# Rework of the first image's start-up: pooling split across engines, hidden layer in two activations, first base moved to ScalarE, TensorE warm-up matmuls

A Trainium2 kernel in raw Bass, reviewed for correctness before it was run.

## The reference

~~~python
import numpy as np
import jax
import jax.numpy as jnp
def _softmax(x, axis=-1):
    return jax.nn.softmax(x, axis=axis)
def _gelu(x):
    return jax.nn.gelu(x, approximate=True)
def _silu(x):
    return jax.nn.silu(x)
def _sigmoid(x):
    return jax.nn.sigmoid(x)
def _layernorm(x, axis=-1, eps=1e-05):
    m = jnp.mean(x, axis=axis, keepdims=True)
    v = jnp.var(x, axis=axis, keepdims=True)
    return (x - m) / jnp.sqrt(v + eps)
def _scatter_add(tgt, idx, src, axis=0):
    return tgt.at[idx].add(src)
def _segment_sum(src, seg, n):
    return jax.ops.segment_sum(src, seg, n)
kernel_name = 'mk_conv_seq_d2_conv_nchw192_r2_a106ce'
def setup_inputs(seed: int=0):
    np.random.seed(seed)
    _w = jnp.asarray
    def _rec_inputs():
        import jax
        import jax.numpy as jnp
        _gk = jax.random.key(seed)
        x = -4.65e-05 + 0.9999 * jax.random.normal(jax.random.fold_in(_gk, 1), (4, 96, 128, 128), jnp.float32)
        return x
    x = _rec_inputs()
    def _L0_conv_setup():
        import jax, jax.numpy as jnp
        import numpy as np
        DIM = 96
        K = 3
        RED = 4
        B, H, W = (4, 128, 128)
        EPS = 1e-05
        def _make_mask():
            m = np.ones((DIM, 1, K, K), np.float32)
            m[:, :, K // 2, K // 2:] = 0.0
            m[:, :, K // 2 + 1:] = 0.0
            return jnp.asarray(m)
        MASK = _make_mask()
        key = jax.random.key(seed)
        ks = jax.random.split(key, 4)
        r = DIM // RED
        return {'x': jax.random.normal(ks[0], (B, DIM, H, W), jnp.float32), 'w1': jax.random.normal(ks[1], (r, DIM), jnp.float32) * 0.05, 'gamma': jnp.ones((r,), jnp.float32), 'beta': jnp.zeros((r,), jnp.float32), 'running_mean': jnp.zeros((r,), jnp.float32), 'running_var': jnp.ones((r,), jnp.float32), 'w2': jax.random.normal(ks[2], (DIM * K * K, r), jnp.float32) * 0.05, 'b2': jnp.zeros((DIM * K * K,), jnp.float32), 'bias': jnp.zeros((DIM,), jnp.float32)}
    _L0_conv_all = _L0_conv_setup()
    _L0_conv_in = {k: v for k, v in _L0_conv_all.items() if k in ('w1', 'gamma', 'beta', 'running_mean', 'running_var', 'w2', 'b2', 'bias')}
    del _L0_conv_all
    def _L1_conv_setup():
        import jax, jax.numpy as jnp
        import numpy as np
        REPARAM_OFFSET = 2.0 ** (-18)
        PEDESTAL = REPARAM_OFFSET ** 2
        BETA_MIN = 1e-06
        BOUND_BETA = (BETA_MIN + PEDESTAL) ** 0.5
        BOUND_GAMMA = PEDESTAL ** 0.5
        INVERSE = False
        def _nn_init(v):
            return jnp.sqrt(jnp.maximum(v + PEDESTAL, PEDESTAL))
        def _nn_reparam(v, bound):
            return jnp.square(jnp.maximum(v, bound)) - PEDESTAL
        key = jax.random.key(seed)
        N, C, H, W = (4, 96, 128, 128)
        x = jax.random.normal(key, (N, C, H, W), dtype=jnp.float32)
        beta = _nn_init(jnp.ones((C,), dtype=jnp.float32))
        gamma = _nn_init(0.1 * jnp.eye(C, dtype=jnp.float32))
        return {'x': x, 'beta': beta, 'gamma': gamma}
    _L1_conv_all = _L1_conv_setup()
    _L1_conv_in = {k: v for k, v in _L1_conv_all.items() if k in ('beta', 'gamma')}
    del _L1_conv_all
    return {'x': x, 'L0_conv_w1': _L0_conv_in['w1'], 'L0_conv_gamma': _L0_conv_in['gamma'], 'L0_conv_beta': _L0_conv_in['beta'], 'L0_conv_running_mean': _L0_conv_in['running_mean'], 'L0_conv_running_var': _L0_conv_in['running_var'], 'L0_conv_w2': _L0_conv_in['w2'], 'L0_conv_b2': _L0_conv_in['b2'], 'L0_conv_bias': _L0_conv_in['bias'], 'L1_conv_beta': _L1_conv_in['beta'], 'L1_conv_gamma': _L1_conv_in['gamma']}
def reference(x, L0_conv_w1, L0_conv_gamma, L0_conv_beta, L0_conv_running_mean, L0_conv_running_var, L0_conv_w2, L0_conv_b2, L0_conv_bias, L1_conv_beta, L1_conv_gamma):
    import jax
    import jax.numpy as jnp
    def _L0_conv_ref(x, w1, gamma, beta, running_mean, running_var, w2, b2, bias):
        import jax, jax.numpy as jnp
        import numpy as np
        DIM = 96
        K = 3
        RED = 4
        B, H, W = (4, 128, 128)
        EPS = 1e-05
        def _make_mask():
            m = np.ones((DIM, 1, K, K), np.float32)
            m[:, :, K // 2, K // 2:] = 0.0
            m[:, :, K // 2 + 1:] = 0.0
            return jnp.asarray(m)
        MASK = _make_mask()
        b, c, h, w = x.shape
        pooled = x.mean(axis=(2, 3))
        t = pooled @ w1.T
        t = gamma * (t - running_mean) * jax.lax.rsqrt(running_var + EPS) + beta
        t = jax.nn.relu(t)
        wt = t @ w2.T + b2
        wt = wt.reshape(b * DIM, 1, K, K) * jnp.tile(MASK, (b, 1, 1, 1))
        out = jax.lax.conv_general_dilated(x.reshape(1, b * c, h, w), wt, window_strides=(1, 1), padding=((1, 1), (1, 1)), feature_group_count=b * DIM, dimension_numbers=('NCHW', 'OIHW', 'NCHW'))
        out = out + jnp.tile(bias, (b,))[None, :, None, None]
        return out.reshape(b, c, h, w)
    def _L1_conv_ref(x, beta, gamma):
        import jax, jax.numpy as jnp
        import numpy as np
        REPARAM_OFFSET = 2.0 ** (-18)
        PEDESTAL = REPARAM_OFFSET ** 2
        BETA_MIN = 1e-06
        BOUND_BETA = (BETA_MIN + PEDESTAL) ** 0.5
        BOUND_GAMMA = PEDESTAL ** 0.5
        INVERSE = False
        def _nn_init(v):
            return jnp.sqrt(jnp.maximum(v + PEDESTAL, PEDESTAL))
        def _nn_reparam(v, bound):
            return jnp.square(jnp.maximum(v, bound)) - PEDESTAL
        beta_eff = _nn_reparam(beta, BOUND_BETA)
        gamma_eff = _nn_reparam(gamma, BOUND_GAMMA)
        x2 = x * x
        denom_sq = jnp.einsum('nchw,ic->nihw', x2, gamma_eff)
        denom_sq = denom_sq + beta_eff[None, :, None, None]
        norm = jnp.sqrt(denom_sq) if INVERSE else jax.lax.rsqrt(denom_sq)
        return x * norm
    def _gn(v, G=32, eps=1e-05):
        B_, C_, H_, W_ = v.shape
        g = v.reshape(B_, G, C_ // G, H_, W_)
        m = jnp.mean(g, axis=(2, 3, 4), keepdims=True)
        s = jnp.var(g, axis=(2, 3, 4), keepdims=True)
        return ((g - m) / jnp.sqrt(s + eps)).reshape(v.shape)
    def _ln_c(v, eps=1e-06):
        m = jnp.mean(v, axis=1, keepdims=True)
        s = jnp.var(v, axis=1, keepdims=True)
        return (v - m) / jnp.sqrt(s + eps)
    def _ln_t(v, eps=1e-05):
        m = jnp.mean(v, axis=-1, keepdims=True)
        s = jnp.var(v, axis=-1, keepdims=True)
        return (v - m) / jnp.sqrt(s + eps)
    def _to_tokens(v):
        B_, C_, H_, W_ = v.shape
        return v.reshape(B_, C_, H_ * W_).transpose(0, 2, 1)
    def _from_tokens(t, like):
        B_, C_, H_, W_ = like.shape
        return t.transpose(0, 2, 1).reshape(B_, C_, H_, W_)
    x = _L0_conv_ref(x, L0_conv_w1, L0_conv_gamma, L0_conv_beta, L0_conv_running_mean, L0_conv_running_var, L0_conv_w2, L0_conv_b2, L0_conv_bias)
    x = _L1_conv_ref(x, L1_conv_beta, L1_conv_gamma)
    return x
_drawn_inputs = setup_inputs
def setup_inputs(seed=0):
    import zlib
    import numpy as np
    out = dict(_drawn_inputs(seed))
    spreads = {'L0_conv_gamma': (1.0, 0.6),
     'L0_conv_beta': (0.0, 0.1),
     'L0_conv_running_mean': (0.0, 0.1),
     'L0_conv_running_var': (1.0, 0.6),
     'L0_conv_b2': (0.0, 0.1),
     'L0_conv_bias': (0.0, 0.1),
     'L1_conv_beta': (1.0, 0.2)}
    factors = {'L0_conv_w1': 8.0, 'L1_conv_gamma': 5.155}
    for name, (base, spread) in spreads.items():
        noise = np.random.default_rng([zlib.crc32(name.encode()), seed]).standard_normal(out[name].shape)
        drawn = base * np.exp(spread * noise) if base else spread * noise
        out[name] = jnp.asarray(drawn.astype(out[name].dtype))
    for name, factor in factors.items():
        out[name] = (out[name] * factor).astype(out[name].dtype)
    return out
~~~

## The kernel before

This version passed the check below.

~~~python
from contextlib import ExitStack
import numpy as np
import concourse.bass as bass
from concourse import mybir
F32 = mybir.dt.float32
BF16 = mybir.dt.bfloat16
ALU = mybir.AluOpType
ACT = mybir.ActivationFunctionType
AX = mybir.AxisListType
BN_EPS = 1e-5
OFFSET = 2.0 ** -18
PEDESTAL = OFFSET ** 2
BETA_BOUND = (1e-6 + PEDESTAL) ** 0.5
GAMMA_BOUND = PEDESTAL ** 0.5
def steps(text):
    return tuple((w.rstrip("0123456789"), int(w[len(w.rstrip("0123456789")):] or 0)) for w in text.split())
ACT_STEPS = tuple(map(steps, (
    "rsqrt0 square2 base rsqrt1 rsqrt2 ahead0 pool2 rsqrt3 ahead1 pool3",
    "rsqrt0 square2 base rsqrt1 rsqrt2 ahead0 pool4 rsqrt3 ahead1 pool5",
    "rsqrt0 square2 base rsqrt1 rsqrt2 hidden taps ahead0 rsqrt3 ahead1",
    "rsqrt0 square2 base rsqrt1 rsqrt2 ahead0 pool0 rsqrt3 ahead1 pool1")))
PE_STEPS = tuple(map(steps, (
    "den0 den1 den2 next den3 after",
    "den0 den1 den2 next den3 after",
    "den0 den1 den2 hidden next taps den3 after",
    "den0 den1 den2 next den3 after")))
SP_STEPS = tuple(map(steps, (
    "store0 move0 store1 move1 store2 move2 late5 store3",
    "store0 move0 store1 move1 load0 store2 move2 load1 store3",
    "store0 move0 store1 move1 load2 store2 move2 store3",
    "store0 move0 store1 move1 load3 store2 move2 load4 store3")))
POOL_STEPS = tuple(map(steps, (
    "scale0 square3 scale1 scale2 scale3",
    "scale0 square3 scale1 scale2 scale3",
    "scale0 square3 scale1 scale2 scale3",
    "scale0 square3 scale1 scale2 scale3")))
PACK = (("w1", 72), ("w2", 384), ("bias", 3), ("bn", 4), ("beta", 1), ("gamma", 96))
SLOTS = 3
QUARTERS = 4
UP_LEFT, UP, UP_RIGHT, LEFT = range(4)
TAPS = 4
TAP_AT = {UP_LEFT: (0, 0), UP: (0, 1), UP_RIGHT: (0, 2), LEFT: (1, 0)}
def conv_gdn(nc, x, par, biasrow, out):
    B, C, H, W = x.shape
    QR = H // QUARTERS
    CD = C // SLOTS
    P = C + CD
    ROWS, COLS = QR + 1, W + 1
    UR = 8
    UNITS = QR // UR
    N = UR * W
    BANK = 512
    G = P // TAPS
    BIAS_PARTS = 3
    CUT = QR // 2
    PIECES = [(h, s) for h in range(2) for s in range(SLOTS)]
    ACT_SLOT, PE_SLOTS = 1, (0, 2)
    CONVS = UNITS * SLOTS
    NORMS = UNITS * QUARTERS
    assert P == 128 and N % BANK == 0 and UNITS % 2 == 0
    ctx = ExitStack()
    with ctx:
        def sb(name, shape, dt=F32):
            return ctx.enter_context(nc.sbuf_tensor(name, shape, dt))
        def sem(name):
            return ctx.enter_context(nc.semaphore(name))
        ximg = sb("ximg", [P, 2, SLOTS, ROWS * COLS])
        y = sb("y", [P, 2, SLOTS, N])
        yd = sb("yd", [C, 2, N])
        sq = sb("sq", [C, QUARTERS, N])
        norm = sb("norm", [C, QUARTERS, N])
        pool_out = sb("pool_out", [P, 2, (QR - CUT + 1) * COLS], BF16)
        part = sb("part", [P, len(PIECES)])
        taps = sb("taps", [P, 2 * SLOTS * TAPS])
        diag = sb("diag", [P, 2, SLOTS, P])
        ident = sb("ident", [P, P])
        hid = sb("hid", [P, TAPS])
        bnw = sb("bnw", [P, 5])
        beta_e = sb("beta_e", [C, 1])
        gam_e = sb("gam_e", [C, C])
        par_s = sb("par_s", [P, par.shape[1]])
        w1r = sb("w1r", [P, SLOTS, TAPS, G])
        bias_f = sb("bias_f", [BIAS_PARTS * 32, 2, SLOTS * P])
        bias_b = sb("bias_b", [BIAS_PARTS * 32, SLOTS * P], BF16)
        bias_p = sb("bias_p", [BIAS_PARTS * 32, SLOTS, P], BF16)
        ones = sb("ones", [BIAS_PARTS * 32, BANK], BF16)
        at = 0
        cols = {}
        for name, n in PACK:
            cols[name] = par_s[:, at:at + n]
            at += n
        w1_s = cols["w1"].rearrange("p (s r) -> p s r", s=SLOTS)
        w2_s = cols["w2"].rearrange("p (s m) -> p s m", s=SLOTS)
        bias_s, bnp, beta_s, gam_s = cols["bias"], cols["bn"], cols["beta"][0:C], cols["gamma"][0:C]
        R = w1_s.shape[2]
        warm = sb("warm", [P, 1])
        acc = ctx.enter_context(nc.psum_tensor("acc", [P, 2, N], F32))
        den = ctx.enter_context(nc.psum_tensor("den", [P, 2, N], F32))
        hid_ps = den[:, 1, 0:1]
        taps_ps = den[:, 1, BANK:BANK + SLOTS * TAPS]
        par_loaded = sem("par_loaded")
        x_loaded = [sem(f"x_loaded{i}") for i in range(len(PIECES))]
        pads_zeroed = sem("pads_zeroed")
        ones_set = sem("ones_set")
        setup = sem("setup")
        setup_own = sem("setup_own")
        bn_root = sem("bn_root")
        consts_ready = sem("consts_ready")
        pooled_act = sem("pooled_act")
        pooled_dve = sem("pooled_dve")
        hid_summed = sem("hid_summed")
        hid_ready = sem("hid_ready")
        taps_summed = sem("taps_summed")
        taps_ready = sem("taps_ready")
        diag_ready = sem("diag_ready")
        ident_ready = sem("ident_ready")
        ident_zeroed = sem("ident_zeroed")
        bias_zeroed = sem("bias_zeroed")
        bias_loaded = sem("bias_loaded")
        bias_split = sem("bias_split")
        based_act = sem("based_act")
        based_pe = sem("based_pe")
        tap_added = sem("tap_added")
        convolved = sem("convolved")
        d_moved = [sem(f"d_moved{i}") for i in range(2)]
        squared = sem("squared")
        squared_d = sem("squared_d")
        summed = sem("summed")
        normed = sem("normed")
        warmed = sem("warmed")
        scaled = sem("scaled")
        stored = [sem(f"stored{g}") for g in range(QUARTERS)]
        def conv_no(b, u, s):
            return b * CONVS + (u * SLOTS + s)
        def norm_no(b, u, g):
            return b * NORMS + (u * QUARTERS + g)
        def unit_no(b, u):
            return b * UNITS + u
        def act_bases(b, u):
            return unit_no(b, u) + 1
        def pe_bases(b, u, s):
            return unit_no(b, u) * len(PE_SLOTS) + PE_SLOTS.index(s) + 1
        def above_zero(n):
            return not isinstance(n, int) or n > 0
        def img(b):
            if isinstance(b, int):
                return ximg[:, b % 2]
            return ximg[:, bass.ds(b % 2, 1)].rearrange("p o s n -> p (o s) n")
        def img_rows(b, s):
            return img(b)[:, s, :].rearrange("p (r c) -> p r c", c=COLS)
        def tap_in(b, u, s, tap):
            r, c = TAP_AT[tap]
            at = (r + u * UR) * COLS + c
            return img(b)[:, s, at:at + UR * COLS].rearrange("p (r c) -> p r c", c=COLS)[:, :, 0:W]
        def tap_w(b, s, tap):
            at = s * TAPS + tap
            if isinstance(b, int):
                at += (b % 2) * SLOTS * TAPS
                return taps[:, at:at + 1]
            return taps[:, bass.ds((b % 2) * (SLOTS * TAPS) + at, 1)]
        def piece_rows(h):
            return (0, CUT) if h == 0 else (CUT, ROWS)
        def in_rows(ap):
            return ap.rearrange("p (r c) -> p r c", c=W)
        def quarter(u, g):
            return y[0:C, u % 2, g] if g < SLOTS else yd[:, u % 2]
        def out_rows(b, u, g):
            r = g * QR + u * UR
            if isinstance(b, int):
                return out[b, :, r:r + UR, :].rearrange("c r w -> c (r w)")
            return out[bass.ds(b, 1), :, r:r + UR, :].rearrange("o c r w -> (o c) (r w)")
        def load_piece(sp, b, i):
            h, s = PIECES[i]
            r0, r1 = piece_rows(h)
            src = x[b] if isinstance(b, int) else x[bass.ds(b, 1)].rearrange("o c h w -> (o c) h w")
            top = max(r0, 1) if s == 0 else r0
            a = s * QR - 1
            sp.dma_start(img_rows(b, s)[0:C, top:r1, 1:COLS], src[:, a + top:a + r1, :]).then_inc(x_loaded[i], 16)
            a = SLOTS * QR - 1
            sp.dma_start(img_rows(b, s)[C:P, r0:r1, 1:COLS],
                         src[s * CD:(s + 1) * CD, a + r0:a + r1, :]).then_inc(x_loaded[i], 16)
        def move_d(sp, b, u, s):
            sp.wait_ge(convolved, conv_no(b, u, s) + 1)
            sp.dma_start(yd[s * CD:(s + 1) * CD, u % 2], y[C:P, u % 2, s]).then_inc(d_moved[u % 2], 16)
        def store(sp, b, u, g):
            sp.wait_ge(scaled, norm_no(b, u, g) + 1)
            sp.dma_start(out_rows(b, u, g), norm[:, g]).then_inc(stored[g], 16)
        def load_next(sp, b, i):
            h, s = PIECES[i]
            sp.wait_ge(convolved, conv_no(b, 2 * h + 1, s) + 1)
            sp.wait_ge(x_loaded[i], 32 * (b + 2))
            load_piece(sp, b + 2, i)
        def sp_unit(sp, b, u):
            nb, nu = (b, u + 1) if u < UNITS - 1 else (b + 1, 0)
            for what, g in SP_STEPS[u]:
                if what == "store":
                    store(sp, b, u, g)
                elif what == "move" and nb < B:
                    move_d(sp, nb, nu, g)
                elif what in ("load", "late"):
                    lb = b - 1 if what == "late" else b
                    if 0 <= lb < B - 2:
                        load_next(sp, lb, g)
        def pool_on_act(act, b, i, k):
            h, s = PIECES[i]
            r0, r1 = piece_rows(h)
            r0 = max(r0, 1)
            act.wait_ge(x_loaded[i], 32 * (b + 1))
            src = img(b)[:, s, r0 * COLS:r1 * COLS]
            n = k if isinstance(b, int) and b == 0 else (b - 1) * len(PIECES) + ACT_POOLS + k
            if above_zero(n - 1):
                act.wait_ge(pooled_act, n - 1)
            nc.scalar.activation(pool_out[:, k % 2, 0:(r1 - r0) * COLS], src, ACT.Copy,
                                 accum_out=part[:, i:i + 1]).then_inc(pooled_act, 1)
        def hidden(act, b):
            act.wait_ge(hid_summed, b + 1)
            for t in range(TAPS):
                rows = slice(t * G, (t + 1) * G)
                ins = nc.scalar.activation(hid[rows, t:t + 1], hid_ps[rows], ACT.Relu, bias=bnw[rows, 1:2], scale=bnw[rows, 0:1])
            ins.then_inc(hid_ready, 1)
        def read_taps(act, b):
            act.wait_ge(taps_summed, b + 1)
            if isinstance(b, int):
                dst = taps[:, (b % 2) * SLOTS * TAPS:(b % 2 + 1) * SLOTS * TAPS]
            else:
                dst = taps[:, bass.ds((b % 2) * (SLOTS * TAPS), SLOTS * TAPS)]
            nc.scalar.copy(dst, taps_ps).then_inc(taps_ready, 1)
            act.wait_ge(taps_ready, b + 1)
            for s in PE_SLOTS:
                dst = diag[:, b % 2, s] if isinstance(b, int) else diag[:, bass.ds(b % 2, 1), s].rearrange("p o m -> p (o m)")
                nc.scalar.activation(dst, ident[:, :], ACT.Copy, scale=tap_w(b, s, UP)).then_inc(diag_ready, 1)
        def base(act, b, u, s):
            n = conv_no(b, u, s)
            if above_zero(n - 1):
                act.wait_ge(tap_added, 2 * n - 2)
            nc.scalar.activation(in_rows(acc[:, n_parity(u, s)]), tap_in(b, u, s, UP), ACT.Identity,
                                 bias=bias_s[:, s:s + 1], scale=tap_w(b, s, UP)).then_inc(based_act, 1)
        def n_parity(u, s):
            return (u * SLOTS + s) % 2
        def square(act, b, u, g):
            if above_zero(unit_no(b, u)):
                act.wait_ge(summed, norm_no(b, u, g) - QUARTERS + 1)
            act.wait_ge(convolved, conv_no(b, u, g) + 1)
            nc.scalar.activation(sq[:, g], quarter(u, g), ACT.Square).then_inc(squared, 1)
        def d_count(b, u):
            return (b * (UNITS // 2) + (u // 2 + 1)) * (16 * SLOTS)
        def rsqrt(act, b, u, g):
            act.wait_ge(summed, norm_no(b, u, g) + 1)
            if above_zero(unit_no(b, u)):
                act.wait_ge(stored[g], unit_no(b, u) * 16)
            nc.scalar.activation(norm[:, g], den[0:C, g % 2], ACT.Abs_reciprocal_sqrt,
                                 bias=beta_e[:, 0:1]).then_inc(normed, 1)
        def act_unit(act, b, u, last, pools):
            nb, nu = (b, u + 1) if u < UNITS - 1 else (b + 1, 0)
            conv = not (last and u == UNITS - 1)
            for what, g in ACT_STEPS[u]:
                if what == "ahead" and conv:
                    square(act, nb, nu, g)
                elif what == "square":
                    square(act, b, u, g)
                elif what == "rsqrt":
                    rsqrt(act, b, u, g)
                elif what == "base" and conv:
                    base(act, nb, nu, ACT_SLOT)
                elif what == "pool" and pools:
                    pool_on_act(act, b + 2 if u == UNITS - 1 else b + 1, g, g)
                elif last:
                    continue
                elif what == "hidden":
                    hidden(act, b + 1)
                elif what == "taps":
                    read_taps(act, b + 1)
        def hidden_sums(pe, b):
            if b == 0:
                pe.wait_ge(pooled_dve, DVE_POOLS)
                pe.wait_ge(pooled_act, ACT_POOLS)
            else:
                pe.wait_ge(pooled_act, ACT_POOLS + b * len(PIECES))
                pe.wait_ge(normed, norm_no(b - 1, TAPS_UNIT, 1) + 1)
            for i, (h, s) in enumerate(PIECES):
                ins = nc.tensor.matmul(hid_ps, w1r[:, s].rearrange("p t g -> p (t g)"), part[:, i:i + 1],
                                       start=i == 0, stop=i == len(PIECES) - 1)
            ins.then_inc(hid_summed, 1)
        def tap_sums(pe, b):
            pe.wait_ge(hid_ready, b + 1)
            for s in range(SLOTS):
                at = BANK + s * TAPS
                ins = nc.tensor.matmul(den[:, 1, at:at + TAPS], w2_s[:, s], hid[:, :], start=True, stop=True)
            ins.then_inc(taps_summed, 1)
        def base_on_pe(pe, b, u, s):
            n = conv_no(b, u, s)
            pe.wait_ge(diag_ready, b * len(PE_SLOTS) + PE_SLOTS.index(s) + 1)
            if above_zero(n - 1):
                pe.wait_ge(tap_added, 2 * n - 2)
            rows = BANK // W
            src = tap_in(b, u, s, UP)
            for j in range(N // BANK):
                dst = acc[:, n_parity(u, s), j * BANK:(j + 1) * BANK]
                nc.tensor.matmul(dst, diag[:, b % 2, s], src[:, j * rows:(j + 1) * rows], start=True, stop=False)
                ins = nc.tensor.matmul(dst, bias_p[:, s], ones[:, :], start=False, stop=True)
            ins.then_inc(based_pe, 1)
        def denominators(pe, b, u, g, last=False):
            n = norm_no(b, u, g)
            if g < SLOTS:
                pe.wait_ge(squared, unit_no(b, u) * SLOTS + g + 1)
            else:
                pe.wait_ge(squared_d, unit_no(b, u) + 1)
            if above_zero(n - 1):
                pe.wait_ge(normed, n - 1)
            if not last and (u, g) == (TAPS_UNIT, 3):
                pe.wait_ge(taps_ready, b + 2)
            if n == 1:
                pe.wait_ge(taps_ready, 1)
            for j in range(0, N, BANK):
                ins = nc.tensor.matmul(den[0:C, g % 2, j:j + BANK], gam_e[:, :], sq[:, g, j:j + BANK], start=True, stop=True)
            ins.then_inc(summed, 1)
        def pe_unit(pe, b, u, last):
            nb, nu = (b, u + 1) if u < UNITS - 1 else (b + 1, 0)
            fb, fu = (nb, nu + 1) if nu < UNITS - 1 else (nb + 1, 0)
            for what, g in PE_STEPS[u]:
                if what == "den":
                    denominators(pe, b, u, g, last)
                elif what == "hidden" and not last:
                    hidden_sums(pe, b + 1)
                elif what == "taps" and not last:
                    tap_sums(pe, b + 1)
                elif what == "next" and nb < B:
                    base_on_pe(pe, nb, nu, PE_SLOTS[1])
                elif what == "after" and fb < B:
                    base_on_pe(pe, fb, fu, PE_SLOTS[0])
        def n_scaled(b, u, s):
            return norm_no(b, u, s) - 2 * QUARTERS + 1
        def sums(b, u, s):
            return in_rows(acc[:, n_parity(u, s)])
        def blocks_y(u, s):
            return in_rows(y[:, u % 2, s])
        def tap_up_left(dve, b, u, s):
            if s == ACT_SLOT:
                dve.wait_ge(based_act, act_bases(b, u))
            else:
                dve.wait_ge(based_pe, pe_bases(b, u, s))
            if (u, s) == (0, 0):
                dve.wait_ge(taps_ready, b + 1)
            nc.vector.scalar_tensor_tensor(out=sums(b, u, s), in0=tap_in(b, u, s, UP_LEFT), scalar=tap_w(b, s, UP_LEFT),
                                           in1=sums(b, u, s), op0=ALU.mult, op1=ALU.add).then_inc(tap_added, 1)
        def tap_up_right(dve, b, u, s):
            dve.wait_ge(tap_added, 2 * conv_no(b, u, s) + 1)
            if unit_no(b, u) >= 2:
                dve.wait_ge(scaled, n_scaled(b, u, s))
                dve.wait_ge(d_moved[u % 2], d_count(b, u) - 16 * SLOTS)
            nc.vector.scalar_tensor_tensor(out=blocks_y(u, s), in0=tap_in(b, u, s, UP_RIGHT), scalar=tap_w(b, s, UP_RIGHT),
                                           in1=sums(b, u, s), op0=ALU.mult, op1=ALU.add).then_inc(tap_added, 1)
        def tap_left(dve, b, u, s):
            dve.wait_ge(tap_added, 2 * conv_no(b, u, s) + 2)
            nc.vector.scalar_tensor_tensor(out=blocks_y(u, s), in0=tap_in(b, u, s, LEFT), scalar=tap_w(b, s, LEFT),
                                           in1=blocks_y(u, s), op0=ALU.mult, op1=ALU.add).then_inc(convolved, 1)
        def square_d(pool, b, u):
            pool.wait_ge(d_moved[u % 2], d_count(b, u))
            nc.gpsimd.tensor_tensor(sq[:, SLOTS], quarter(u, SLOTS), quarter(u, SLOTS), ALU.mult).then_inc(squared_d, 1)
        def scale(pool, b, u, g):
            pool.wait_ge(normed, norm_no(b, u, g) + 1)
            nc.gpsimd.tensor_tensor(norm[:, g], quarter(u, g), norm[:, g], ALU.mult).then_inc(scaled, 1)
        TAPS_UNIT = UNITS - 2
        POOL_ON_ACT = (0, 2, 4, 5)
        POOL_ON_DVE = (1, 3)
        ACT_POOLS, DVE_POOLS = len(POOL_ON_ACT), len(POOL_ON_DVE)
        block = ctx.enter_context(nc.Block())
        @block.sync
        def _(sp):
            sp.wait_ge(pads_zeroed, 1)
            for i in range(len(PIECES)):
                load_piece(sp, 0, i)
            for i in range(len(PIECES)):
                sp.wait_ge(x_loaded[i], 32)
                load_piece(sp, 1, i)
            for s in range(SLOTS):
                move_d(sp, 0, 0, s)
            for b in range(B):
                for u in range(UNITS):
                    sp_unit(sp, b, u)
            for g in range(QUARTERS):
                sp.wait_ge(stored[g], 16 * UNITS * B)
        @block.scalar
        def _(act):
            act.dma_start(par_s[:, :], par[:, :]).then_inc(par_loaded, 16)
            act.wait_ge(bias_zeroed, 1)
            for i in range(BIAS_PARTS):
                act.dma_start(bias_f[32 * i:32 * i + 1, 0], biasrow[:, :]).then_inc(bias_loaded, 16)
            act.wait_ge(ones_set, 1)
            nc.scalar.activation(warm[:, :], warm[:, :], ACT.Abs_reciprocal_sqrt).then_inc(warmed, 1)
            act.wait_ge(setup, 1)
            nc.scalar.activation(bnw[:, 3:4], bnw[:, 2:3], ACT.Abs_reciprocal_sqrt).then_inc(bn_root, 1)
            for k, i in enumerate(POOL_ON_ACT):
                pool_on_act(act, 0, i, k)
            act.wait_ge(consts_ready, 1)
            hidden(act, 0)
            act.wait_ge(ident_ready, 1)
            read_taps(act, 0)
            base(act, 0, 0, ACT_SLOT)
            pool_on_act(act, 1, 0, 0)
            pool_on_act(act, 1, 1, 1)
            square(act, 0, 0, 0)
            square(act, 0, 0, 1)
            for u in range(UNITS - 1):
                act_unit(act, 0, u, False, True)
            with act.Fori(1, B - 1) as b:
                act_unit(act, b - 1, UNITS - 1, False, True)
                for u in range(UNITS - 1):
                    act_unit(act, b, u, False, True)
            act_unit(act, B - 2, UNITS - 1, False, False)
            for u in range(UNITS):
                act_unit(act, B - 1, u, True, False)
        @block.tensor
        def _(pe):
            pe.wait_ge(consts_ready, 1)
            hidden_sums(pe, 0)
            tap_sums(pe, 0)
            pe.wait_ge(bias_split, 1)
            base_on_pe(pe, 0, 0, PE_SLOTS[0])
            base_on_pe(pe, 0, 0, PE_SLOTS[1])
            base_on_pe(pe, 0, 1, PE_SLOTS[0])
            for b in range(B):
                for u in range(UNITS):
                    pe_unit(pe, b, u, b == B - 1)
        @block.vector
        def _(dve):
            nc.vector.memset(warm[:, :], 1.0).then_inc(ones_set, 1)
            nc.vector.memset(hid[:, :], 0.0)
            nc.vector.memset(w1r[:, :], 0.0)
            nc.vector.memset(ones[:, :], 1.0)
            nc.vector.memset(bias_f[:, :], 0.0).then_inc(bias_zeroed, 1)
            dve.wait_ge(par_loaded, 16)
            nc.vector.tensor_scalar(bnw[:, 2:3], bnp[:, 3:4], BN_EPS, None, ALU.add).then_inc(setup, 1)
            step = [0]
            def chained(ins):
                step[0] += 1
                ins.then_inc(setup_own, 1)
                dve.wait_ge(setup_own, step[0])
            chained(nc.vector.tensor_scalar(gam_s, gam_s, GAMMA_BOUND, None, ALU.max))
            chained(nc.vector.tensor_tensor(gam_e[:, :], gam_s, gam_s, ALU.mult))
            chained(nc.vector.tensor_scalar(gam_e[:, :], gam_e[:, :], PEDESTAL, None, ALU.subtract))
            chained(nc.vector.tensor_scalar(beta_s, beta_s, BETA_BOUND, None, ALU.max))
            chained(nc.vector.tensor_tensor(beta_e[:, :], beta_s, beta_s, ALU.mult))
            chained(nc.vector.tensor_scalar(beta_e[:, :], beta_e[:, :], PEDESTAL, None, ALU.subtract))
            for t in range(TAPS):
                chained(nc.vector.tensor_copy(w1r[:, :, t, 0:R], w1_s))
            dve.wait_ge(bn_root, 1)
            v, r, q = bnw[:, 2:3], bnw[:, 3:4], bnw[:, 4:5]
            for _ in range(2):
                chained(nc.vector.tensor_tensor(q, r, r, ALU.mult))
                chained(nc.vector.tensor_tensor(q, q, v, ALU.mult))
                chained(nc.vector.tensor_scalar(q, q, -0.5, 1.5, ALU.mult, ALU.add))
                chained(nc.vector.tensor_tensor(r, r, q, ALU.mult))
            chained(nc.vector.tensor_tensor(r, r, bnp[:, 0:1], ALU.mult))
            chained(nc.vector.tensor_tensor(q, r, bnp[:, 2:3], ALU.mult))
            chained(nc.vector.tensor_tensor(bnw[:, 1:2], bnp[:, 1:2], q, ALU.subtract))
            nc.vector.tensor_scalar(bnw[:, 0:1], r, 1.0 / (H * W), None, ALU.mult).then_inc(consts_ready, 1)
            dve.wait_ge(bias_loaded, 16 * BIAS_PARTS)
            b_at, rest, part_b = bias_f[:, 0], bias_f[:, 1], bias_b[:, :]
            for i in range(BIAS_PARTS):
                chained(nc.vector.tensor_copy(part_b, b_at))
                row = slice(32 * i, 32 * i + 32)
                chained(nc.vector.tensor_copy(bias_p[row].rearrange("p s m -> p (s m)"), bias_b[row]))
                chained(nc.vector.tensor_tensor(rest, b_at, part_b, ALU.subtract))
                chained(nc.vector.tensor_copy(b_at, rest))
            nc.vector.tensor_copy(rest[:, 0:1], b_at[:, 0:1]).then_inc(bias_split, 1)
            for j in POOL_ON_DVE:
                h, s = PIECES[j]
                r0, r1 = piece_rows(h)
                r0 = max(r0, 1)
                dve.wait_ge(x_loaded[j], 32)
                nc.vector.reduce_sum(part[:, j:j + 1], img(0)[:, s, r0 * COLS:r1 * COLS], AX.X).then_inc(pooled_dve, 1)
            blocks = [(b, u, s) for b in range(B) for u in range(UNITS) for s in range(SLOTS)]
            for n, block_n in enumerate(blocks):
                tap_up_left(dve, *block_n)
                if n:
                    tap_left(dve, *blocks[n - 1])
                tap_up_right(dve, *block_n)
            tap_left(dve, *blocks[-1])
        @block.gpsimd
        def _(pool):
            nc.gpsimd.memset(ximg[:, :, :, :].rearrange("p b s (r c) -> p (b s r) c", c=COLS)[:, :, 0:1], 0.0)
            nc.gpsimd.memset(ximg[0:C, :, 0, 1:COLS], 0.0).then_inc(pads_zeroed, 1)
            nc.gpsimd.memset(ident[:, :], 0.0).then_inc(ident_zeroed, 1)
            pool.wait_ge(ident_zeroed, 1)
            nc.gpsimd.affine_select(out=ident[:, :], in_=ident[:, :], compare_op=ALU.not_equal, fill=1.0, base=0,
                                    pattern=[[-1, P]], channel_multiplier=1).then_inc(ident_ready, 1)
            with pool.Fori(0, B) as b:
                for u in range(UNITS):
                    for what, g in POOL_STEPS[u]:
                        if what == "scale":
                            scale(pool, b, u, g)
                        else:
                            square_d(pool, b, u)
_OUT = (4, 96, 128, 128)
def kernel(x, L0_conv_w1, L0_conv_gamma, L0_conv_beta, L0_conv_running_mean, L0_conv_running_var, L0_conv_w2,
           L0_conv_b2, L0_conv_bias, L1_conv_beta, L1_conv_gamma):
    import concourse.bacc as bacc
    from concourse.bass_utils import run_bass_kernel_spmd
    w1t, w2, gammat = np.asarray(L0_conv_w1).T, np.asarray(L0_conv_w2), np.asarray(L1_conv_gamma).T
    C, R = w1t.shape
    CD, G, taps = C // SLOTS, 128 // TAPS, w2.reshape(C, -1, R)
    def by_slots(a):
        return np.stack([np.concatenate([a, a[s * CD:(s + 1) * CD]]) for s in range(SLOTS)], 1)
    w2_rows = np.zeros((TAPS, G, C), np.float32)
    w2_rows[:, :R] = taps[:, :TAPS].transpose(1, 2, 0)
    w2_rows[:, R] = np.asarray(L0_conv_b2).reshape(C, -1)[:, :TAPS].T
    bn = np.zeros((TAPS, G, 4), np.float32)
    for i, a in enumerate((L0_conv_gamma, L0_conv_beta, L0_conv_running_mean, L0_conv_running_var)):
        bn[:, :R, i] = np.asarray(a)
    bn[:, R, 1] = 1.0
    bias = by_slots(np.asarray(L0_conv_bias).reshape(-1, 1))
    fields = {
        "w1": by_slots(w1t).reshape(128, -1),
        "w2": by_slots(w2_rows.reshape(128, C).T).transpose(2, 1, 0).reshape(128, -1),
        "bias": bias.reshape(128, SLOTS),
        "bn": bn.reshape(128, 4),
        "beta": np.pad(np.asarray(L1_conv_beta).reshape(-1, 1), ((0, CD), (0, 0))),
        "gamma": np.pad(gammat, ((0, CD), (0, 0))),
    }
    arrays = {
        "x": np.ascontiguousarray(x),
        "par": np.ascontiguousarray(np.concatenate([fields[name] for name, _ in PACK], 1)),
        "biasrow": np.ascontiguousarray(bias.reshape(128, SLOTS).T.reshape(1, -1)),
    }
    nc = bacc.Bacc("TRN2", target_bir_lowering=False, num_devices=1)
    aps = {n: nc.dram_tensor(f"in_{n}", a.shape, F32, kind="ExternalInput").ap() for n, a in arrays.items()}
    out = nc.dram_tensor("out_y", _OUT, F32, kind="ExternalOutput").ap()
    conv_gdn(nc, out=out, **aps)
    r = run_bass_kernel_spmd(nc, [{f"in_{n}": a for n, a in arrays.items()}], core_ids=[0])
    return r.results[0]["out_y"]
~~~

## The change

The change shortens the path from the first load to the first convolution block. The last pooled piece is split between ScalarE and VectorE, and each pooled column is fed to the hidden-layer matmul as soon as it is ready. Fourteen throw-away matmuls keep TensorE busy meanwhile. The hidden layer becomes one batch-norm activation plus one masked Relu against a 0/1 matrix `own_tap`, and ScalarE computes the base of block (0,0,0) so that VectorE need not wait for a diagonal matrix and a matmul.

~~~diff
--- before.py
+++ after.py
@@ -69,14 +69,15 @@
         yd = sb("yd", [C, 2, N])
         sq = sb("sq", [C, QUARTERS, N])
         norm = sb("norm", [C, QUARTERS, N])
         pool_out = sb("pool_out", [P, 2, (QR - CUT + 1) * COLS], BF16)
-        part = sb("part", [P, len(PIECES)])
+        part = sb("part", [P, len(PIECES) + 1])
         taps = sb("taps", [P, 2 * SLOTS * TAPS])
         diag = sb("diag", [P, 2, SLOTS, P])
         ident = sb("ident", [P, P])
         hid = sb("hid", [P, TAPS])
-        bnw = sb("bnw", [P, 5])
+        bnw = sb("bnw", [P, 6])
+        own_tap = sb("own_tap", [P, TAPS])
         beta_e = sb("beta_e", [C, 1])
         gam_e = sb("gam_e", [C, C])
         par_s = sb("par_s", [P, par.shape[1]])
         w1r = sb("w1r", [P, SLOTS, TAPS, G])
@@ -108,9 +109,11 @@
         consts_ready = sem("consts_ready")
         pooled_act = sem("pooled_act")
         pooled_dve = sem("pooled_dve")
         hid_summed = sem("hid_summed")
+        hid_normed = sem("hid_normed")
         hid_ready = sem("hid_ready")
+        own_tap_written = sem("own_tap_written")
         taps_summed = sem("taps_summed")
         taps_ready = sem("taps_ready")
         diag_ready = sem("diag_ready")
         ident_ready = sem("ident_ready")
@@ -136,11 +139,14 @@
             return b * NORMS + (u * QUARTERS + g)
         def unit_no(b, u):
             return b * UNITS + u
         def act_bases(b, u):
-            return unit_no(b, u) + 1
+            return unit_no(b, u) + 2
         def pe_bases(b, u, s):
-            return unit_no(b, u) * len(PE_SLOTS) + PE_SLOTS.index(s) + 1
+            return unit_no(b, u) * len(PE_SLOTS) + PE_SLOTS.index(s)
+        def diagonals(b, s):
+            place = PE_SLOTS.index(s) if b else len(PE_SLOTS) - 1 - PE_SLOTS.index(s)
+            return b * len(PE_SLOTS) + place + 1
         def above_zero(n):
             return not isinstance(n, int) or n > 0
         def img(b):
             if isinstance(b, int):
@@ -200,36 +206,51 @@
                 elif what in ("load", "late"):
                     lb = b - 1 if what == "late" else b
                     if 0 <= lb < B - 2:
                         load_next(sp, lb, g)
+        def first_rows(i, part_of):
+            r0, r1 = piece_rows(PIECES[i][0])
+            r0, mid = max(r0, 1), (r0 + r1) // 2
+            return {"all": (r0, r1), "top": (r0, mid), "end": (mid, r1)}[part_of]
+        def first_pool(engine, i, part_of):
+            r0, r1 = first_rows(i, part_of)
+            engine.wait_ge(x_loaded[i], 32)
+            src = img(0)[:, PIECES[i][1], r0 * COLS:r1 * COLS]
+            col = len(PIECES) if part_of == "end" else i
+            if engine is nc.vector:
+                nc.vector.reduce_sum(part[:, col:col + 1], src, AX.X).then_inc(pooled_dve, 1)
+            else:
+                k = [p[0] for p in POOL_ON_ACT].index(i)
+                if k > 1:
+                    engine.wait_ge(pooled_act, k - 1)
+                nc.scalar.activation(pool_out[:, k % 2, 0:(r1 - r0) * COLS], src, ACT.Copy,
+                                     accum_out=part[:, col:col + 1]).then_inc(pooled_act, 1)
         def pool_on_act(act, b, i, k):
             h, s = PIECES[i]
             r0, r1 = piece_rows(h)
             r0 = max(r0, 1)
             act.wait_ge(x_loaded[i], 32 * (b + 1))
             src = img(b)[:, s, r0 * COLS:r1 * COLS]
-            n = k if isinstance(b, int) and b == 0 else (b - 1) * len(PIECES) + ACT_POOLS + k
-            if above_zero(n - 1):
-                act.wait_ge(pooled_act, n - 1)
+            n = (b - 1) * len(PIECES) + ACT_POOLS + k
+            act.wait_ge(pooled_act, n - 1)
             nc.scalar.activation(pool_out[:, k % 2, 0:(r1 - r0) * COLS], src, ACT.Copy,
                                  accum_out=part[:, i:i + 1]).then_inc(pooled_act, 1)
         def hidden(act, b):
             act.wait_ge(hid_summed, b + 1)
-            for t in range(TAPS):
-                rows = slice(t * G, (t + 1) * G)
-                ins = nc.scalar.activation(hid[rows, t:t + 1], hid_ps[rows], ACT.Relu, bias=bnw[rows, 1:2], scale=bnw[rows, 0:1])
-            ins.then_inc(hid_ready, 1)
+            nc.scalar.activation(bnw[:, 5:6], hid_ps, ACT.Identity, bias=bnw[:, 1:2], scale=bnw[:, 0:1]).then_inc(hid_normed, 1)
+            act.wait_ge(hid_normed, b + 1)
+            nc.scalar.activation(hid[:, :], own_tap[:, :], ACT.Relu, scale=bnw[:, 5:6]).then_inc(hid_ready, 1)
         def read_taps(act, b):
             act.wait_ge(taps_summed, b + 1)
             if isinstance(b, int):
                 dst = taps[:, (b % 2) * SLOTS * TAPS:(b % 2 + 1) * SLOTS * TAPS]
             else:
                 dst = taps[:, bass.ds((b % 2) * (SLOTS * TAPS), SLOTS * TAPS)]
             nc.scalar.copy(dst, taps_ps).then_inc(taps_ready, 1)
             act.wait_ge(taps_ready, b + 1)
-            for s in PE_SLOTS:
-                dst = diag[:, b % 2, s] if isinstance(b, int) else diag[:, bass.ds(b % 2, 1), s].rearrange("p o m -> p (o m)")
-                nc.scalar.activation(dst, ident[:, :], ACT.Copy, scale=tap_w(b, s, UP)).then_inc(diag_ready, 1)
+        def diagonal(act, b, s):
+            dst = diag[:, b % 2, s] if isinstance(b, int) else diag[:, bass.ds(b % 2, 1), s].rearrange("p o m -> p (o m)")
+            nc.scalar.activation(dst, ident[:, :], ACT.Copy, scale=tap_w(b, s, UP)).then_inc(diag_ready, 1)
         def base(act, b, u, s):
             n = conv_no(b, u, s)
             if above_zero(n - 1):
                 act.wait_ge(tap_added, 2 * n - 2)
@@ -269,18 +290,25 @@
                 elif what == "hidden":
                     hidden(act, b + 1)
                 elif what == "taps":
                     read_taps(act, b + 1)
+                    for s in PE_SLOTS:
+                        diagonal(act, b + 1, s)
         def hidden_sums(pe, b):
             if b == 0:
-                pe.wait_ge(pooled_dve, DVE_POOLS)
-                pe.wait_ge(pooled_act, ACT_POOLS)
+                order = [(0, pooled_act, 1), (2, pooled_act, 2), (1, pooled_dve, 1), (4, pooled_act, 3),
+                         (3, pooled_dve, 2), (5, pooled_act, 4), (len(PIECES), pooled_dve, 3)]
             else:
-                pe.wait_ge(pooled_act, ACT_POOLS + b * len(PIECES))
+                order = [(i, pooled_act, ACT_POOLS + b * len(PIECES)) for i in range(len(PIECES))]
                 pe.wait_ge(normed, norm_no(b - 1, TAPS_UNIT, 1) + 1)
-            for i, (h, s) in enumerate(PIECES):
-                ins = nc.tensor.matmul(hid_ps, w1r[:, s].rearrange("p t g -> p (t g)"), part[:, i:i + 1],
-                                       start=i == 0, stop=i == len(PIECES) - 1)
+            for k, (i, pooled, n) in enumerate(order):
+                if b == 0 or k == 0:
+                    pe.wait_ge(pooled, n)
+                ins = nc.tensor.matmul(hid_ps, w1r[:, (i % len(PIECES) % SLOTS if i < len(PIECES) else SLOTS - 1)].rearrange("p t g -> p (t g)"), part[:, i:i + 1],
+                                       start=k == 0, stop=k == len(order) - 1)
+                if b == 0 and i == 1:
+                    for _ in range(WAKING):
+                        nc.tensor.matmul(den[0:P, 0, 0:BANK], bias_p[:, 0], ones[:, :], start=True, stop=True)
             ins.then_inc(hid_summed, 1)
         def tap_sums(pe, b):
             pe.wait_ge(hid_ready, b + 1)
             for s in range(SLOTS):
@@ -288,9 +316,9 @@
                 ins = nc.tensor.matmul(den[:, 1, at:at + TAPS], w2_s[:, s], hid[:, :], start=True, stop=True)
             ins.then_inc(taps_summed, 1)
         def base_on_pe(pe, b, u, s):
             n = conv_no(b, u, s)
-            pe.wait_ge(diag_ready, b * len(PE_SLOTS) + PE_SLOTS.index(s) + 1)
+            pe.wait_ge(diag_ready, diagonals(b, s))
             if above_zero(n - 1):
                 pe.wait_ge(tap_added, 2 * n - 2)
             rows = BANK // W
             src = tap_in(b, u, s, UP)
@@ -334,9 +362,11 @@
             return in_rows(acc[:, n_parity(u, s)])
         def blocks_y(u, s):
             return in_rows(y[:, u % 2, s])
         def tap_up_left(dve, b, u, s):
-            if s == ACT_SLOT:
+            if (b, u, s) == (0, 0, 0):
+                dve.wait_ge(based_act, 1)
+            elif s == ACT_SLOT:
                 dve.wait_ge(based_act, act_bases(b, u))
             else:
                 dve.wait_ge(based_pe, pe_bases(b, u, s))
             if (u, s) == (0, 0):
@@ -359,11 +389,12 @@
             nc.gpsimd.tensor_tensor(sq[:, SLOTS], quarter(u, SLOTS), quarter(u, SLOTS), ALU.mult).then_inc(squared_d, 1)
         def scale(pool, b, u, g):
             pool.wait_ge(normed, norm_no(b, u, g) + 1)
             nc.gpsimd.tensor_tensor(norm[:, g], quarter(u, g), norm[:, g], ALU.mult).then_inc(scaled, 1)
+        WAKING = 14
         TAPS_UNIT = UNITS - 2
-        POOL_ON_ACT = (0, 2, 4, 5)
-        POOL_ON_DVE = (1, 3)
+        POOL_ON_ACT = ((0, "all"), (2, "all"), (4, "all"), (5, "top"))
+        POOL_ON_DVE = ((1, "all"), (3, "all"), (5, "end"))
         ACT_POOLS, DVE_POOLS = len(POOL_ON_ACT), len(POOL_ON_DVE)
         block = ctx.enter_context(nc.Block())
         @block.sync
         def _(sp):
@@ -389,15 +420,19 @@
             act.wait_ge(ones_set, 1)
             nc.scalar.activation(warm[:, :], warm[:, :], ACT.Abs_reciprocal_sqrt).then_inc(warmed, 1)
             act.wait_ge(setup, 1)
             nc.scalar.activation(bnw[:, 3:4], bnw[:, 2:3], ACT.Abs_reciprocal_sqrt).then_inc(bn_root, 1)
-            for k, i in enumerate(POOL_ON_ACT):
-                pool_on_act(act, 0, i, k)
+            for i, part_of in POOL_ON_ACT:
+                first_pool(act, i, part_of)
+            act.wait_ge(own_tap_written, TAPS + 1)
             act.wait_ge(consts_ready, 1)
             hidden(act, 0)
             act.wait_ge(ident_ready, 1)
             read_taps(act, 0)
+            base(act, 0, 0, 0)
+            diagonal(act, 0, PE_SLOTS[1])
             base(act, 0, 0, ACT_SLOT)
+            diagonal(act, 0, PE_SLOTS[0])
             pool_on_act(act, 1, 0, 0)
             pool_on_act(act, 1, 1, 1)
             square(act, 0, 0, 0)
             square(act, 0, 0, 1)
@@ -412,21 +447,19 @@
                 act_unit(act, B - 1, u, True, False)
         @block.tensor
         def _(pe):
             pe.wait_ge(consts_ready, 1)
+            pe.wait_ge(bias_split, 1)
             hidden_sums(pe, 0)
             tap_sums(pe, 0)
-            pe.wait_ge(bias_split, 1)
-            base_on_pe(pe, 0, 0, PE_SLOTS[0])
             base_on_pe(pe, 0, 0, PE_SLOTS[1])
             base_on_pe(pe, 0, 1, PE_SLOTS[0])
             for b in range(B):
                 for u in range(UNITS):
                     pe_unit(pe, b, u, b == B - 1)
         @block.vector
         def _(dve):
             nc.vector.memset(warm[:, :], 1.0).then_inc(ones_set, 1)
-            nc.vector.memset(hid[:, :], 0.0)
             nc.vector.memset(w1r[:, :], 0.0)
             nc.vector.memset(ones[:, :], 1.0)
             nc.vector.memset(bias_f[:, :], 0.0).then_inc(bias_zeroed, 1)
             dve.wait_ge(par_loaded, 16)
@@ -463,14 +496,10 @@
                 chained(nc.vector.tensor_copy(bias_p[row].rearrange("p s m -> p (s m)"), bias_b[row]))
                 chained(nc.vector.tensor_tensor(rest, b_at, part_b, ALU.subtract))
                 chained(nc.vector.tensor_copy(b_at, rest))
             nc.vector.tensor_copy(rest[:, 0:1], b_at[:, 0:1]).then_inc(bias_split, 1)
-            for j in POOL_ON_DVE:
-                h, s = PIECES[j]
-                r0, r1 = piece_rows(h)
-                r0 = max(r0, 1)
-                dve.wait_ge(x_loaded[j], 32)
-                nc.vector.reduce_sum(part[:, j:j + 1], img(0)[:, s, r0 * COLS:r1 * COLS], AX.X).then_inc(pooled_dve, 1)
+            for i, part_of in POOL_ON_DVE:
+                first_pool(dve, i, part_of)
             blocks = [(b, u, s) for b in range(B) for u in range(UNITS) for s in range(SLOTS)]
             for n, block_n in enumerate(blocks):
                 tap_up_left(dve, *block_n)
                 if n:
@@ -481,8 +510,13 @@
         def _(pool):
             nc.gpsimd.memset(ximg[:, :, :, :].rearrange("p b s (r c) -> p (b s r) c", c=COLS)[:, :, 0:1], 0.0)
             nc.gpsimd.memset(ximg[0:C, :, 0, 1:COLS], 0.0).then_inc(pads_zeroed, 1)
             nc.gpsimd.memset(ident[:, :], 0.0).then_inc(ident_zeroed, 1)
+            nc.gpsimd.memset(own_tap[:, :], 0.0).then_inc(own_tap_written, 1)
+            for t in range(TAPS):
+                pool.wait_ge(own_tap_written, t + 1)
+                nc.gpsimd.memset(own_tap[t * G:(t + 1) * G, t:t + 1], 1.0).then_inc(own_tap_written, 1)
+            pool.wait_ge(own_tap_written, TAPS + 1)
             pool.wait_ge(ident_zeroed, 1)
             nc.gpsimd.affine_select(out=ident[:, :], in_=ident[:, :], compare_op=ALU.not_equal, fill=1.0, base=0,
                                     pattern=[[-1, P]], channel_multiplier=1).then_inc(ident_ready, 1)
             with pool.Fori(0, B) as b:
~~~

## The check

The check is the build for the chip, then a run in the instruction-level simulator with its race detector on. The run must end, and the outputs must be finite and agree with the reference within bounds. The ways it can end:

A. it passes
B. a data race: two accesses to the same memory (SBUF, PSUM or DRAM) that nothing orders, a PSUM bank conflict among them
C. a semaphore race: a wait that different increments can meet, or an increment or clear that is not ordered with a wait and can change what the wait sees
D. deadlock or hang: instructions wait on each other for ever, whether the build finds the cycle, the simulator stops, or the run times out
E. NaN or inf turns up in an output or on the way
F. wrong values: finite, but they differ from the reference by more than the check allows
G. a read of memory that was never written or still holds another tile's data, or an access out of bounds
H. the build refuses the kernel: no space, an operand or instruction that the hardware rules do not allow, or a check of the builder such as low-precision accumulation
I. the chip stops the program with an error

## The review, before the run

**Base counters.** ScalarE now issues `base(act, 0, 0, 0)` and then `base(act, 0, 0, ACT_SLOT)`, so `based_act` reaches 1 and 2. VectorE waits for 1 at block (0,0,0) and for `unit_no + 2` = 2 at (0,0,1). Unit 1 then needs 3, which is the third base.

TensorE drops one base. Its order is (0,0,2), (0,1,0), (0,1,2), (0,2,0), giving `based_pe` 1, 2, 3, 4. `unit_no*2 + index` gives the same 1, 2, 3, 4.

**Diagonals.** For image 0 ScalarE writes slot 2, then slot 0. `diagonals(0, 2)` = 1 and `diagonals(0, 0)` = 2. Later images write slots 0 then 2, and `diagonals(1, 0)` = 3, `diagonals(1, 2)` = 4. All match.

**acc.** Blocks 0 and 1 use the two halves of `acc`, which lie in different banks, and neither base needs a wait. `base_on_pe(0,0,2)` reuses half 0 after `tap_added >= 2`. `base_on_pe(0,1,0)` reuses half 1 after `tap_added >= 4`. VectorE can reach both values with `based_act` alone, so there is no cycle.

**Pooling, image 0.**
- Piece 5 covers rows 16 to 33; `mid` is 24, so "top" is 16–24 and "end" is 24–33, with no gap or overlap.
- Column 6 takes `SLOTS - 1` = 2, which is piece 5's slot; the other columns take `i % 3`.
- TensorE's waits of 1, 2, 3, 4 on `pooled_act` follow ScalarE's order 0, 2, 4, 5. Its waits of 1, 2, 3 on `pooled_dve` follow pieces 1, 3 and the end of 5.
- `pool_out` is reused at k = 2 and 3 after `pooled_act >= 1` and `>= 2`.
- `ACT_POOLS` is still 4, so later images' counts stay true; image 1 ends at 10, which is what TensorE waits for.
- `part` is overwritten for image 1 only after `hid_summed`.

**Hidden layer.** `bnw[:, 5:6]` is written by one activation and read by the next after `hid_normed >= b + 1`. That counter rises once per image, inside the ScalarE loop as well. `hid` is now written whole, so removing its memset leaves no unwritten bytes. TensorE's read of the old `hid` precedes the next `hid_summed`. Relu(`own_tap` × value) equals the former block pattern, including row R, where the bias is 1.

**own_tap.** Five increments, each memset waiting for the one before. ScalarE waits for `TAPS + 1` = 5. Nothing GpSimd does there depends on ScalarE.

**Image reads.** ScalarE waited on `x_loaded[0]` before its new base, and the zeroed pads are ordered through SyncE's `pads_zeroed` wait. VectorE inherits this through `based_act`. Reloads still wait on `convolved`, which follows the new base.

**Warm-up matmuls.** They read `bias_p` and `ones`, both ordered by the `bias_split` wait now moved ahead of `hidden_sums`. They write the first bank of `den[:, 0]`, while the open accumulation lives in `den[:, 1, 0:1]`, two banks further on. The Trainium skill's PSUM page says a starting matmul clears written-bits only in its own bank, so the pooled sum survives. No other engine reads `den[:, 0]` until `denominators` overwrites its 96 rows.

The fourteen overwrite one another with no semaphore between them. The skill's TensorE page says matmuls start and complete in program order. The accepted version already accumulated into `hid_ps` unsynchronised.

**Start-up order.** `bias_split` needs only ScalarE's DMAs and `bn_root`, both issued before ScalarE waits for TensorE. There is no deadlock.

**Space.** About 190 KB per partition, and a few dozen semaphores. Both fit.

**Least trusted place.** `if engine is nc.vector` needs the block's argument to be the same object as `nc.vector`. If it were not, `first_pool(dve, 1, "all")` would reach `.index(1)` on a list without 1 and the build would stop. Mixed use of `dve` and `nc.vector` suggests one object but does not prove it. Second is the unsynchronised overwriting by the warm-up matmuls, should the race detector excuse only accumulation.

A 82%, B 6%, C 1%, D 2%, E 1%, F 2%, G 1%, H 4%, I 1%.

Forecast: A

## The result

The version passed the check.

## An earlier try

An earlier version of this change failed with a data race:

~~~text
RaceCondition: Serialization hazard (Pool instruction with Q7 core 0 writing SBUF partitions 32-47 then Pool instruction with Q7 core 2 writing SBUF partitions 32-47): the earlier instruction is Pool instruction #10 and engine Pool is only synchronized with Pool instructions through #8 when the current instruction issues; two Q7 cores both reading, or both writing, the same 16 SBUF partitions at the same time can corrupt data and hang the Pool engine (seen on trn2 hardware). Make the Pool engine wait for the earlier instruction's completion before it issues the current one.
Earlier instruction:
I-1940 :  PL Memset out=[dt.float32@own_tap_set+129:[[4, 32], [1, 1]]] mode=Const constant=1065353216 
Current instruction:
I-1944 :  PL TensorScalarAffineSelect out=[dt.float32@ident_set:[[128, 128], [1, 128]]] in=[R[Pool_val_1065353216_1945], dt.float32@ident_set:[[128, 128], [1, 128]]] base=0 pattern=[[-1, 128]] channel_multiplier=1 compare_op=AluOpType.not_equal fill_value=nan  update:S[ident_ready]++1
~~~

From that version to this one:

~~~diff
--- before.py
+++ after.py
@@ -112,8 +112,7 @@
         hid_summed = sem("hid_summed")
         hid_normed = sem("hid_normed")
         hid_ready = sem("hid_ready")
-        own_tap_set = sem("own_tap_set")
-        own_tap_zeroed = sem("own_tap_zeroed")
+        own_tap_written = sem("own_tap_written")
         taps_summed = sem("taps_summed")
         taps_ready = sem("taps_ready")
         diag_ready = sem("diag_ready")
@@ -424,7 +423,7 @@
             nc.scalar.activation(bnw[:, 3:4], bnw[:, 2:3], ACT.Abs_reciprocal_sqrt).then_inc(bn_root, 1)
             for i, part_of in POOL_ON_ACT:
                 first_pool(act, i, part_of)
-            act.wait_ge(own_tap_set, 1)
+            act.wait_ge(own_tap_written, TAPS + 1)
             act.wait_ge(consts_ready, 1)
             hidden(act, 0)
             act.wait_ge(ident_ready, 1)
@@ -512,11 +511,11 @@
             nc.gpsimd.memset(ximg[:, :, :, :].rearrange("p b s (r c) -> p (b s r) c", c=COLS)[:, :, 0:1], 0.0)
             nc.gpsimd.memset(ximg[0:C, :, 0, 1:COLS], 0.0).then_inc(pads_zeroed, 1)
             nc.gpsimd.memset(ident[:, :], 0.0).then_inc(ident_zeroed, 1)
-            nc.gpsimd.memset(own_tap[:, :], 0.0).then_inc(own_tap_zeroed, 1)
-            pool.wait_ge(own_tap_zeroed, 1)
+            nc.gpsimd.memset(own_tap[:, :], 0.0).then_inc(own_tap_written, 1)
             for t in range(TAPS):
-                ins = nc.gpsimd.memset(own_tap[t * G:(t + 1) * G, t:t + 1], 1.0)
-            ins.then_inc(own_tap_set, 1)
+                pool.wait_ge(own_tap_written, t + 1)
+                nc.gpsimd.memset(own_tap[t * G:(t + 1) * G, t:t + 1], 1.0).then_inc(own_tap_written, 1)
+            pool.wait_ge(own_tap_written, TAPS + 1)
             pool.wait_ge(ident_zeroed, 1)
             nc.gpsimd.affine_select(out=ident[:, :], in_=ident[:, :], compare_op=ALU.not_equal, fill=1.0, base=0,
                                     pattern=[[-1, P]], channel_multiplier=1).then_inc(ident_ready, 1)
~~~

## Why

The earlier try decides one place, the `own_tap` memsets on GpSimd. The difference between that try and this version is confined to how those memsets are counted and waited for.

**GpSimd cores.** In the failed version, the only wait between the memsets of 1.0 and `affine_select` was the one for `ident_zeroed`. The report names a memset at element 129 of `own_tap`. With four columns that is partition 32, column 1, the write for `t` = 1.

By the message, core 0 wrote partitions 32-47 for that memset, while core 2 writes them for the 128-partition `affine_select`. The two instructions touch different tensors, so no byte is shared. The hazard lies in the cores and partitions.

The Trainium skill's GPSIMD page says that consecutive Pool instructions are no barrier between the Q7 cores. Now `pool.wait_ge(own_tap_written, TAPS + 1)` stands before the select. All five increments must have arrived, so all five memsets are complete.

The new waits came in together. The pair in the message is already ordered by the loop's wait at `t` = 2, which needs three increments; the last wait also covers the memset for `t` = 3. The message does not show that the waits between successive taps are needed beside the last one, and a version without them was not run.

**Base counters.** ScalarE issues the bases of blocks (0,0,0) and (0,0,1), then one per unit, so `unit_no(b, u) + 2` names the right increment. With the old `+ 1`, VectorE could have added to the second half of `acc` before its base was written (not run).

TensorE lost its first base, so `pe_bases` lost its `+ 1`. Suppose the old value had stayed:
- VectorE would wait for `based_pe` 3 in `tap_up_left` of block (0,1,0), before it issues `tap_left` of (0,0,2).
- ScalarE's `square2` of unit 0 needs that `tap_left`, and TensorE's `den2` needs `square2`.
- The third `base_on_pe` stands after `den2` in TensorE's code, so the kernel would stop there (counted, not run).

**Diagonals.** Image 0 writes slot 2 first, and `diagonals` returns 1 for it and 2 for slot 0. The old formula would have returned 2 and then 1. TensorE uses slot 2 first, so by counting this would only have made it wait longer (not run).

**Pooled sums.** Piece 5 is cut at row 24 into 16–24 and 24–33. Column 6 is used only in image 0's `order`; later images list six columns. Had the seventh stayed in for them, image 0's sum would have entered their means (not run).

**Warm-up matmuls.** They write the first bank of `den[:, 0]`. The open sum `hid_ps` is two banks further on. The skill's PSUM page limits the clearing of written-bits by a starting matmul to its own bank, so the partial sum survives. Aiming them at the first bank of `den[:, 1]` would have overwritten it (not run). Their operands are covered by the `bias_split` wait, now placed before `hidden_sums`.

**Hidden layer.** `act.wait_ge(hid_normed, b + 1)` orders the write of `bnw[:, 5:6]` before its use as `scale`. The second activation writes all of `hid`, which replaces the dropped memset.

**What stays open.** The pass is one result for the whole change. It does not test these places apart, and nothing shown says whether the change saves time.

## On a chip

The pass does not show that the fourteen warm-up matmuls keep TensorE at full clock when the real work starts. The Trainium skill's TensorE page describes a free-running activity window whose phase varies from run to run. No chip run is shown.

## The review in hindsight

The forecast was right. The steps that carried it were the counts: `based_act` 1 and 2, then one per unit, `based_pe` from 1 in TensorE's new order, and the diagonals in ScalarE's new order. All agree with the code.

There is a real flaw in the ranking of risk. The review dealt with the place where the earlier try failed in three sentences: "Five increments, each memset waiting for the one before. ScalarE waits for `TAPS + 1` = 5. Nothing GpSimd does there depends on ScalarE." That checks counts and the reader on ScalarE. It does not ask which core writes which partitions, and it never names GpSimd's own `pool.wait_ge(own_tap_written, TAPS + 1)` before `affine_select`.

The slice `own_tap[t * G:(t + 1) * G, t:t + 1]`, which starts at partition 32 for `t` = 1, followed by a 128-partition instruction, was the cue.

Least trust went to `if engine is nc.vector`, and the pass closes that. The second doubt, the warm-up matmuls overwriting each other, drew no report either.

## What to carry to other kernels

When a GpSimd instruction starts at a partition other than 0 and another one near it, not necessarily the next, covers the full range, and both read or both write there, check that a wait for the earlier one's completion or an explicit drain stands between them, even if they touch different tensors. The race report shows that different cores can serve the same 16 partitions in the two instructions. When the producer of one block moves to another engine, recount every increment of both engines' semaphores against each wait.
